# A change to a kernel

A Trainium2 kernel in raw Bass. Each change is traced through the code before it is run; then its result is given, and at the end why.

## The inputs

From the reference program:

~~~python
kernel_name = 'mk_decoder_postln_d1_seqx_r4_4de6a4'
~~~

The reference program's inputs, by name, type and shape:

~~~text
x: float32 [4, 512, 512]
itok_BxS_13_99985: int32 [4, 512]
ctx_2048: float32 [4, 512, 512]
L0_attn_Wq: float32 [512, 512]
L0_attn_Wk: float32 [512, 512]
L0_attn_Wv: float32 [512, 512]
L0_attn_Wo: float32 [512, 512]
L0_attn_Wg1: float32 [512, 32]
L0_attn_Wg2: float32 [32, 512]
L0_attn_norm_weight: float32 [512]
L0_ffn_gate_weight: float32 [128, 512]
L0_ffn_gate_up_proj: float32 [48, 384, 512]
L0_ffn_down_proj: float32 [48, 512, 192]
L0_ffn_old_to_new: int32 [128]
~~~

## The kernel

This version passes the check below. Parts that the changes do not touch are left out, as marked.

~~~python
from contextlib import ExitStack
import numpy as np
import concourse.bass as bass
from concourse import mybir
F32 = mybir.dt.float32
F32R = mybir.dt.float32r
BF16 = mybir.dt.bfloat16
F16 = mybir.dt.float16
I32 = mybir.dt.int32
U32 = mybir.dt.uint32
ALU = mybir.AluOpType
ACT = mybir.ActivationFunctionType
AX = mybir.AxisListType
P = 128
D = 512
KC = D // P
# ... lines 17 to 20 left out
H, HD = 16, 32
G = D // P
HG = P // HD
RANK = 32
LN_EPS, RMS_EPS = 1e-5, 1e-6
# ... lines 26 to 31 left out
OLD, E2, TOPK = 128, 48, 8
# ... lines 33 to 37 left out
GE = 8
# ... lines 39 to 43 left out
LAST = len(PIECES)
SPARE = 2 * P
ARENA = 75 * 256
HALVES = (slice(0, KC // 2), slice(KC // 2, KC))
# ... lines 48 to 54 stand in the diff
def pack_rows(arrays, parts):
    out = np.zeros((P, sum(int(np.prod(shape)) for _, _, shape in parts)), np.float32)
    at = 0
    for name, rows, shape in parts:
        n = int(np.prod(shape))
# ... lines 60 to 62 left out
def shape_constants():
    f = np.float32
    i = np.arange(P)
    lam = -(f(2.0) ** (f(-8.0) * (np.arange(H, dtype=f) + f(1)) / f(H))).astype(f)
    diff = (i[None, :] - i[:, None]).astype(f)
    decay = np.where(diff[:, None, :] >= 0, np.exp(lam[None, :, None] * np.maximum(diff, 0)[:, None, :]), 0).astype(f)
    dq = np.exp(lam[:, None] * (i[None, :].astype(f) + f(1)))
    dk = np.exp(lam[None, :] * (f(P - 1) - i[:, None].astype(f)))
    lam_c = np.exp(lam * f(P))
    theta = f(10000.0) ** (f(-2.0) * np.arange(HD // 2, dtype=f) / f(HD))
    ang = (np.arange(SEQ, dtype=f)[:, None] * theta[None, :].astype(f)).astype(f)
    cos, sin = np.cos(ang).astype(f), np.sin(ang).astype(f)
    cos2 = np.concatenate([cos, cos], 1).reshape(CH, P, HD).transpose(1, 0, 2)
    sin2 = np.concatenate([-sin, sin], 1).reshape(CH, P, HD).transpose(1, 0, 2)
    by_row = np.repeat(np.arange(HG), HD)
    dq_t = np.stack([dq[g * HG + by_row] for g in range(G)], 1)
    lam_t = np.stack([lam_c[g * HG + by_row] for g in range(G)], 1)
# ... lines 80 to 85 stand in the diff
        "n_iota": np.broadcast_to(np.arange(E2), (P, E2)),
        "ab_iota": np.broadcast_to(np.concatenate([np.arange(NA) + 1, np.arange(NBB)]), (P, NA + NBB)),
        "place_no": (2 * np.arange(HALF)[:, None] + np.arange(2 * GE)[None, :] % 2),
        "row_ids": (NT * i[:, None] + np.arange(NT)[None, :]),
        "spread": (np.arange(GE * NA)[:, None] % NA == np.arange(HALF)[None, :] // (NBB // 2)),
        "own_b": (np.arange(HALF)[:, None] % (NBB // 2) == np.arange(NBB // 2)[None, :]),
        "diag8": (np.arange(GE * NA)[:, None] // NA == np.arange(GE)[None, :]),
    }
    c = {k: np.ascontiguousarray(v, dtype=f) for k, v in c.items()}
    c["spare"] = (TOK + i[:, None] + P * (np.arange(SLOT_T)[None, :] % 2)).astype(np.int32)
    return c
def build(nc, d):
    with ExitStack() as ctx:
        def sb(name, shape, dt=F32):
            return ctx.enter_context(nc.sbuf_tensor(name, shape, dt))
        def sem(name):
            return ctx.enter_context(nc.semaphore(name))
        def sem2(name):
            return [sem(name + "_even"), sem(name + "_odd")]
        def unpack(name, parts):
            pack = sb(name, [P, sum(int(np.prod(shape)) for _, _, shape in parts)])
            packs[name] = pack
            views, at = [], 0
            for _, rows, shape in parts:
                n = int(np.prod(shape))
                part = pack[0:rows, at:at + n]
                if len(shape) == 2:
                    part = part.rearrange("p (a b) -> p a b", b=shape[1])
                views.append(part)
                at += n
            return views
        packs = {}
        def whole(t):
            return t[(slice(None),) * len(t.shape)]
        arena = sb("arena", [P, ARENA])
        cut = [0]
        def take(name, shape, dt=F32):
            words = int(np.prod(shape[1:])) * mybir.dt.size(dt) // 4
            at, cut[0] = cut[0], cut[0] + (words + 7) // 8 * 8
            assert cut[0] <= ARENA, (name, cut[0])
            part = arena[0:shape[0], at:at + words]
            if dt != F32:
                part = part.bitcast(dt)
            axes = "abcd"[:len(shape) - 1]
            if len(axes) == 1:
                return part
            return part.rearrange(f"p ({' '.join(axes)}) -> p {' '.join(axes)}", **dict(zip(axes[1:], shape[2:])))
        x1_d = nc.dram_tensor("x1_rows", (TOK + SPARE, D), F32, kind="Internal").ap()
        x2_d = nc.dram_tensor("x2_rows", (TOK + SPARE, ROW), F32, kind="Internal").ap()
        y_d = nc.dram_tensor("y_rows", (TOK + SPARE, D), F32, kind="Internal").ap()
# ... lines 136 to 142 stand in the diff
        o_hi = sb("o_hi", [P, KC, P], F32R); o_lo = sb("o_lo", [P, KC, P], F32R)
        gatew = sb("gatew", [OLD, D])
        o2n_i = sb("o2n_i", [OLD, 1], I32)
        ones = sb("ones", [P, P])
        zero = sb("zero", [P, D])
        minus_half = sb("minus_half", [P, H])
        warm = sb("warm", [P, H])
        decay = take("decay", [P, H, P])
# ... lines 151 to 156 left out
        by_place = lambda z: z.rearrange("p (g j) t -> p j g t", j=HG)
        k_dec = take("k_dec", [P, 2, D])
        v = take("v", [P, 2, D])
        qT = take("qT", [P, G, P])
        q_decT = take("q_decT", [P, G, P])
        kT = take("kT", [P, G, P])
        weighted = take("weighted", [P, H, P])
        wg2 = sb("wg2", [KC * RANK, D])
        g1 = take("g1", [KC * RANK, P])
        tanh_gate = take("tanh_gate", [P, G, P])
        state = take("state", [P, 2, G, P])
        state_dec = take("state_dec", [P, G, P])
# ... lines 169 to 174 stand in the diff
        r1 = take("r1", [P, D])
        stat1 = take("stat1", [P, 6]); mv1 = take("mv1", [P, 2]); ve1 = take("ve1", [P, 1]); rstd1 = take("rstd1", [P, 1])
        x1o = sb("x1o", [P, 2, D])
        tok_i = sb("tok_i", [P, NT], I32)
# ... lines 179 to 207 left out
        router = sb("router", [P, KC, E2])
        o2n_f = sb("o2n_f", [OLD, 1])
        pick = sb("pick", [OLD, E2])
        kept_bias = sb("kept_bias", [P, E2])
# ... lines 212 to 261 left out
        with ExitStack() as until_c:
            w_hi = until_c.enter_context(nc.sbuf_tensor("w_hi", [P, 4, KC, D], F32R))
            w_lo = until_c.enter_context(nc.sbuf_tensor("w_lo", [P, 4, KC, D], F32R))
# ... lines 265 to 277 left out
        ps = ctx.enter_context(nc.psum_tensor("ps", [P, 8, 512], F32))
        PT, PX, PO, PM, PS = 0, 1, 2, 3, 4
# ... lines 280 to 284 left out
        setup = sem("setup"); zeroed = sem("zeroed"); sort_v = sem("sort_v"); sort_p = sem("sort_p")
        slot_sorted = sem("slot_sorted"); slots_cleared = sem("slots_cleared"); slots_named = sem("slots_named"); name_set = sem("name_set")
        rows_cleared = sem("rows_cleared")
        v_made = sem("v_made"); q_made = sem("q_made"); k_made = sem("k_made")
        v_copied = sem("v_copied")
        q_silu = sem("q_silu"); k_silu = sem("k_silu")
        q_r2 = sem("q_r2"); k_r2 = sem("k_r2")
        q_rotated = sem("q_rotated"); k_rotated = sem("k_rotated"); k_decayed = sem("k_decayed")
        q_turned = sem("q_turned"); k_turned = sem("k_turned")
        qT_copied = sem("qT_copied"); qT_decayed = sem("qT_decayed"); kT_copied = sem("kT_copied")
# ... lines 295 to 301 stand in the diff
        ve_made = sem("ve_made"); rstd_made = sem("rstd_made"); x1_made = sem("x1_made"); x1_kept = sem2("x1_kept")
        slot_token_in = sem("slot_token_in"); x1_got = sem2("x1_got")
        xg1_turned = sem("xg1_turned"); xg1_copied = sem("xg1_copied"); s_made = sem("s_made")
        s_silu = sem("s_silu"); h1_made = sem("h1_made"); h1_turned = sem("h1_turned"); h1_copied = sem("h1_copied")
# ... lines 306 to 309 left out
        pick_v = sem("pick_v"); flagged = sem("flagged"); flags_kept = sem2("flags_kept")
# ... lines 311 to 334 left out
        def last_of(b, c):
            return (b, c - 1) if c else (b - 1, CH - 1)
        def at_least(eng, s, n):
            if not (isinstance(n, int) and n <= 0):
                eng.wait_ge(s, n)
# ... lines 340 to 353 left out
        def experts(eng, step, between=None):
# ... lines 355 to 373 left out
        block = ctx.enter_context(nc.Block())
        @block.sync
        def _(sp):
# ... lines 377 to 380 left out
            sp.dma_start(whole(packs["sort_pack"]), d["sort_pack"]).then_inc(sort_in, 16)
# ... lines 382 to 384 left out
            sp.dma_start(whole(packs["attn_pack"]), d["attn_pack"]).then_inc(attn_in, 16)
            sp.dma_start(xT[:, 1], d["xT"][1]).then_inc(xT_in[1], 16)
            for i in range(KC):
                sp.dma_start(wg2[i * RANK:(i + 1) * RANK, :], d["wg2"]).then_inc(late_in, 16)
            sp.dma_start(whole(decay), d["decay"]).then_inc(late_in, 16)
# ... lines 390 to 393 left out
            sp.dma_start(gatew[:, :], d["gate_weight"]).then_inc(gate_in, 16)
# ... lines 395 to 410 left out
            def a_tile(b, c, first, last):
                t = 4 * b + c
                if not first and not last:
                    bn, cn = next_of(b, c)
                    sp.wait_ge(g1_made, t)
                    sp.dma_start(xT[:, cn % 2], d["xT"][bass.ds(t + 1, 1)].rearrange("a p k t -> (a p) k t")).then_inc(xT_in[cn % 2], 16)
                sp.dma_start(y2_d[bass.ds(P * t, P), :], zero[:, :]).then_inc(y_cleared, 16)
                if isinstance(t, int) and t == 1:
                    spare_rows()
                    sp.wait_ge(w_split, W_PARTS)
                    sp.dma_start(whole(raw), d["ctxw"]).then_inc(ctx_in, 16)
# ... lines 422 to 439 left out
            sp.dma_start(whole(flag_rows), flags_d[0:TOK, :].rearrange("(p j) n -> p j n", j=NT)).then_inc(flags_in, 16)
# ... lines 441 to 468 left out
        @block.tensor
        def _(pe):
            def three_passes(out, a_hi, a_lo, b_hi, b_lo, low=None, between=None):
                for i, (lhs, rhs) in enumerate(((a_hi, b_hi), (a_hi, b_lo), (a_lo, b_hi))):
                    if low and i == 2:
                        pe.wait_ge(*low)
                    for k in range(KC):
                        m = pe.matmul(out, lhs[:, k, :], rhs[:, k, :], start=(i == 0 and k == 0), stop=(i == 2 and k == KC - 1))
# ... lines 477 to 493 stand in the diff
                at_least(pe, add_cut, 3 * b + c)
                pe.wait_ge(xT_in[c % 2], 16 * (2 * b + c // 2 + 1))
                for k in range(KC):
                    m = pe.matmul(ps[k * RANK:(k + 1) * RANK, PM, 0:P], wg1[:, k, :], xT[:, c % 2, k, :], start=True, stop=True, skip_group_check=True)
                m.then_inc(g1_made, 1)
            def sum_squares(b, c):
                t = 4 * b + c
# ... lines 501 to 508 stand in the diff
                pe.wait_ge(read, times)
                for g in range(G):
                    m = pe.transpose(ps[:, PX, g * P:(g + 1) * P], r_wide[:, g * P:(g + 1) * P], eye[:, :])
                m.then_inc(r_turned, 1)
            def project_o(b, c, now, cuts, between=None):
# ... lines 514 to 519 left out
                three_passes(ps[:, PM, :], o_hi, o_lo, w_hi[:, 3], w_lo[:, 3], (oT_copied, t + 1), between).then_inc(wo_made, 1)
            def keep_warm(bank, times):
                for _ in range(times):
                    pe.matmul(ps[:, bank, 0:2 * P], ones[:, :], zero[:, 0:2 * P], start=True, stop=True)
            def pick_router():
                pe.wait_ge(pick_v, 2)
                pe.wait_ge(masked, G)
                for k in range(KC):
                    pe.matmul(ps[:, PS + 1, k * E2:(k + 1) * E2], gatew[:, k * P:(k + 1) * P], pick[:, :], start=True, stop=True)
                pe.matmul(ps[:, PS + 1, KC * E2:(KC + 1) * E2], ones[:, :], pick[:, :], start=True, stop=True).then_inc(sort_p, 1)
            def turn_q(t):
                pe.wait_ge(q_rotated, t + 1)
                at_least(pe, kT_copied, t)
                for g in range(G):
                    m = pe.transpose(ps[:, PT, g * P:(g + 1) * P], q_rot[:, g * P:(g + 1) * P], eye[:, :])
                m.then_inc(q_turned, 1)
            def turn_k(t):
# ... lines 537 to 539 left out
                for g in range(G):
                    m = pe.transpose(ps[:, PT, g * P:(g + 1) * P], k_rot[:, g * P:(g + 1) * P], eye[:, :])
                m.then_inc(k_turned, 1)
            def gate_high(t):
                pe.wait_ge(g1_copied, t + 1)
                for g in range(G):
                    m = pe.matmul(ps[:, PM, g * P:(g + 1) * P], wg2[:, g * P:(g + 1) * P], g1[:, :], start=True, stop=True)
                m.then_inc(gate_made, 1)
            def score(t):
                at_least(pe, masked, 4 * t)
                at_least(pe, ms_plus, t)
                pe.wait_ge(kT_copied, t + 1)
                for g in range(G):
                    for j in range(HG):
                        rows = slice(j * HD, (j + 1) * HD)
                        m = pe.matmul(ps[:, PS + j, g * P:(g + 1) * P], kT[rows, g, :], qT[rows, g, :], start=True, stop=True)
                m.then_inc(scored, 1)
            def own_values(c, t):
                pe.wait_ge(v_copied, t + 1)
                pe.wait_ge(masked, 4 * t + G)
                for g in range(G):
                    for j in range(HG):
                        h = g * HG + j
                        m = pe.matmul(ps[j * HD:(j + 1) * HD, PO, g * P:(g + 1) * P], v[:, c % 2, h * HD:(h + 1) * HD], weighted[:, h, :],
                                      start=(c == 0), stop=True, skip_group_check=True)
                m.then_inc(o_made, 1)
            def a_tile(b, c, first, last):
# ... lines 567 to 575 stand in the diff
                project_q(bn, cn)
                turn_k(t)
                if first:
                    pe.wait_ge(late_in, 16 * (KC + 2))
                gate_high(t)
                if not first:
                    turn_r(*last_of(b, c), q_silu, t + 2)
                if isinstance(t, int) and t == 1:
                    pe.wait_ge(pick_v, 4)
                score(t)
                if c < CH - 1:
# ... lines 587 to 589 left out
                    for g in range(G):
# ... lines 591 to 594 left out
                project_k(bn, cn)
                at_least(pe, o_gated, t)
                if c:
                    pe.wait_ge(st_new, 3 * b + c)
                def from_state(i):
                    if c and i % KC == 1 and i // KC < 3:
                        for g in range(4 * (i // KC) // 3, 4 * (i // KC + 1) // 3):
                            pe.matmul(ps[:, PO, g * P:(g + 1) * P], state[:, (c - 1) % 2, g, :], q_decT[:, g, :],
                                      start=(g == 0), stop=False, skip_group_check=True)
                if first:
                    pe.wait_ge(sort_v, 5)
                else:
                    project_o(*last_of(b, c), t, 3 * b + min(c + 1, 3), from_state)
                own_values(c, t)
            def first_project(n, part, bank, made):
                for i, (lhs, rhs) in enumerate(((x_hi, w_hi[:, n]), (x_hi, w_lo[:, n]), (x_lo, w_hi[:, n]))):
# ... lines 611 to 616 left out
                m.then_inc(made, 1)
            pe.wait_ge(x_high, 1)
            first_project(2, 0, PX, v_made)
            first_project(0, 2, PS + 2, q_made)
            first_project(1, 4, PS + 3, k_made)
# ... lines 622 to 625 left out
            pe.matmul(ps[:, PO, 64:64 + E1 * NT], ones[:, :], flat, start=True, stop=True).then_inc(sort_p, 1)
            pe.wait_ge(attn_in, 16)
            tiles_of_a(pe, a_tile, CH - 1)
            b, c, t = NB - 1, CH - 1, NT - 1
# ... lines 630 to 635 stand in the diff
            pe.wait_ge(zeroed, 1)
            pe.wait_ge(gate_sig, NT)
            keep_warm(PM, 4)
            turn_r(b, c - 1, k_silu, NT)
            pe.wait_ge(o_gated, t)
            pe.wait_ge(st_new, 3 * b + c)
            for g in range(G):
                pe.matmul(ps[:, PO, g * P:(g + 1) * P], state[:, (c - 1) % 2, g, :], q_decT[:, g, :], start=(g == 0), stop=False, skip_group_check=True)
# ... lines 644 to 649 stand in the diff
            project_o(b, c, t, 3 * NB)
            keep_warm(PT, 24)
            BT, BS, BH, BY, BX, BL = 0, 1, 3, 4, 6, (7, 5)
            def expert_of(j):
# ... lines 654 to 656 left out
            def turn_x(p, k, place):
                pe.wait_ge(x1_got[p], 16 * (k + 1))
                at_least(pe, xg1_copied, 2 * k + p)
                for q in range(KC):
                    m = pe.transpose(ps[:, BT, q * P:(q + 1) * P], x1g[:, place, q * P:(q + 1) * P], eye[:, :])
                m.then_inc(xg1_turned, 1)
            def up(j, p, k):
# ... lines 664 to 666 left out
                for half in range(2):
                    cols = slice(half * HALF_D, (half + 1) * HALF_D)
                    three_passes(ps[:, BS + half, 0:HALF_D], x_hi, x_lo, expert_part(w_hi, e)[:, :, cols], expert_part(w_lo, e)[:, :, cols],
                                 (xg1_copied, 2 * k + p + 1)).then_inc(s_made, 1)
            def turn_h(p, k, half):
                pe.wait_ge(h1_made, 2 * (2 * k + p) + half + 1)
                at_least(pe, h1_copied, 2 * k + p)
                for q in range(half * KC // 2, (half + 1) * KC // 2):
                    m = pe.transpose(ps[:, BH, q * P:(q + 1) * P], h1[:, q * P:(q + 1) * P], eye[:, :])
                if half:
                    m.then_inc(h1_turned, 1)
            def turn_x2(p, k, place):
                pe.wait_ge(x2_made, 2 * k + p + 1)
                at_least(pe, x2T_copied, 2 * k + p)
                for q in range(KC):
                    m = pe.transpose(ps[:, BX, q * P:(q + 1) * P], x2o[:, place, q * P:(q + 1) * P], eye[:, :])
                m.then_inc(x2_turned, 1)
            def route(p, k):
                pe.wait_ge(x2T_copied, 2 * k + p + 1)
                at_least(pe, routed, 2 * k + p - 1)
                for q in range(KC):
                    m = pe.matmul(ps[:, BL[p], 0:E2], x2T[:, q, :], router[:, q, :], start=(q == 0), stop=(q == KC - 1))
# ... lines 689 to 706 left out
            pe.wait_ge(o_gated, NT)
# ... lines 708 to 717 left out
            def ahead_of(ns, bank, made):
                pe.wait_ge(tab_v, 2 * made)
# ... lines 720 to 732 left out
            def between(g, m):
# ... lines 734 to 737 left out
            first, second = slice(0, GE), slice(GE, E2)
# ... lines 739 to 780 left out
            def c_expert(n, p, k, left, slot, turn):
                first, last = is_first(n), left == 0
# ... lines 783 to 785 left out
                if not first:
# ... lines 787 to 789 left out
            experts(pe, c_expert, between)
            c_down(1, E2 // 2 - 1)
        @block.scalar
        def _(act):
            def copy_v(b, c):
                t = 4 * b + c
                act.wait_ge(v_made, t + 1)
                if not (isinstance(t, int) and t < 2):
                    act.wait_ge(o_made, t - 1)
                act.activation(v[:, c % 2, :], ps[:, PX, :], ACT.Copy).then_inc(v_copied, 1)
            def silus(b, c, which, bank=PX):
                t = 4 * b + c
                buf, made, done, free = ((q_act, q_made, q_silu, q_rotated), (k_act, k_made, k_silu, k_rotated))[which]
                act.wait_ge(made, t + 1)
                at_least(act, free, t)
                act.activation(buf[:, :], ps[:, bank, :], ACT.Silu).then_inc(done, 1)
            def copy_q(t):
                act.wait_ge(q_turned, t + 1)
                act.activation(whole(qT), ps[:, PT, :].rearrange("p (g t) -> p g t", g=G), ACT.Copy).then_inc(qT_copied, 1)
# ... lines 809 to 814 stand in the diff
            def gate(t):
                act.wait_ge(gate_made, t + 1)
                at_least(act, o_gated, t)
                act.activation(whole(tanh_gate), ps[:, PM, :].rearrange("p (g t) -> p g t", g=G), ACT.Tanh, scale=0.5).then_inc(gate_sig, 1)
            def high_o(t):
                act.wait_ge(o_normed, t + 1)
                at_least(act, wo_made, t)
                act.activation(whole(o_hi), whole(normed), ACT.Copy).then_inc(o_high, 1)
            def square(t):
                act.wait_ge(o_gated, t + 1)
                at_least(act, ms_made, t)
                act.activation(whole(squares), whole(gated), ACT.Square).then_inc(squared, 1)
            def a_tile(b, c, first, last):
# ... lines 828 to 833 stand in the diff
                    spread_r(*last_of(b, c))
                silus(bn, cn, 0)
                copy_k(t)
                gate(t)
                if not first:
                    high_o(t - 1)
                silus(bn, cn, 1)
                if first:
                    high_wo()
                if split_ahead(b, c):
                    high_x(*next_of(bn, cn))
                square(t)
            def spread_r(b, c):
# ... lines 847 to 849 left out
                act.activation(r_wide[:, :].rearrange("p (h i) -> p h i", h=H), rms_inv[:, :].unsqueeze(2).to_broadcast([P, H, HD]),
                               ACT.Copy).then_inc(r_spread, 1)
            def high_x(b, c):
# ... lines 853 to 855 left out
                act.activation(whole(x_hi), xT[:, c % 2], ACT.Copy).then_inc(x_high, 1)
            def high_wo():
                act.wait_ge(wo_in, 16)
                act.wait_ge(attn_in, 16)
                for k in range(KC):
                    m = act.activation(w_hi[:, 3, k, :], raw[:, 3, k, :], ACT.Copy, scale=nw[:, k:k + 1])
                m.then_inc(w_high, 1)
            def high_ctx(e):
                act.activation(w_hi[:, e], raw[:, e], ACT.Copy).then_inc(w_high, 1)
# ... lines 865 to 867 left out
            for at, n in enumerate((2, 0, 1)):
                for i, half in enumerate(HALVES):
                    act.wait_ge(weights_in[2 * at + i], 16)
                    act.activation(w_hi[:, n, half], raw[:, n, half], ACT.Copy).then_inc(w_high, 1)
            copy_v(0, 0)
            silus(0, 0, 0, PS + 2)
            silus(0, 0, 1, PS + 3)
            high_x(0, 1)
# ... lines 876 to 881 stand in the diff
            act.wait_ge(ctx_in, 16)
            act.wait_ge(k_made, NT)
            high_ctx(0)
# ... lines 885 to 890 stand in the diff
            high_ctx(2)
            act.wait_ge(wo_made, NT)
            high_ctx(E1 - 1)
            BT, BS, BH, BX = 0, 1, 3, 6
            def high_x1(p, k):
                act.wait_ge(xg1_turned, 2 * k + p + 1)
                at_least(act, s_made, 2 * (2 * k + p))
                act.activation(whole(x_hi).rearrange("p k t -> p (k t)"), ps[:, BT, :], ACT.Copy).then_inc(x_high, 1)
# ... lines 899 to 904 left out
            def copy_x2(p, k):
                act.wait_ge(x2_turned, 2 * k + p + 1)
                act.activation(whole(x2T).rearrange("p k t -> p (k t)"), ps[:, BX, :], ACT.Copy).then_inc(x2T_copied, 1)
# ... lines 908 to 910 left out
            def b_tile(j, p, k, left, place):
                act.wait_ge(h1_turned, 2 * k + p + 1)
                at_least(act, y1_made, 2 * k + p)
                act.activation(whole(o_hi).rearrange("p k t -> p (k t)"), ps[:, BH, :], ACT.Copy).then_inc(o_high, 1)
# ... lines 915 to 929 left out
            def copy_x(p, k):
                act.wait_ge(c_turned[p], k + 1)
                act.activation(xgT[:, p, 0:2, :], ps[:, CT, 0:2 * CAP].rearrange("p (q s) -> p q s", q=2), ACT.Copy)\
                   .then_inc(c_copied, 1)
            def scale_y(p, k):
# ... lines 935 to 937 left out
                act.activation(ye[:, p, 0, :], ps[0:HALF, CY, :], ACT.Copy, scale=w_col[:, p, 0:1]).then_inc(y_scaled[p], 1)
            def c_expert(n, p, k, left, slot, turn):
                first, last = is_first(n), left == 0
# ... lines 941 to 944 left out
                act.activation(wdn_hi[p][P // 2:P, 1, :], wdn_rest[slot], ACT.Copy).then_inc(dn_high, 1)
# ... lines 946 to 954 left out
                act.activation(hc_hi[P // 2:P, p, :], h_c[P // 2:P, p, :], ACT.Copy).then_inc(h_high, 1)
# ... lines 956 to 970 left out
        def _(dve):
            dve.memset(ones[:, :], 1.0).then_inc(setup, 1)
# ... lines 973 to 984 left out
            def place_tokens():
                dve.wait_ge(sort_p, 1)
                dve.tensor_copy(whole(total).rearrange("p e j -> p (e j)"), ps[:, PO, 64:64 + E1 * NT]).then_inc(sort_v, 1)
                dve.tensor_copy(whole(rank).rearrange("p e j -> p (e j)"), ps[:, PO, 0:E1 * NT]).then_inc(sort_v, 1)
                dve.wait_ge(sort_v, 5)
                for e in range(E1):
                    m = dve.tensor_tensor_scan(cum[:, e, :], ones[:, 0:NT], total[:, e, :], 0.0, ALU.mult, ALU.add)
                m.then_inc(sort_v, 1)
                dve.wait_ge(sort_v, 6)
                for e in range(E1):
                    m = dve.tensor_scalar(lot[:, e, :], tile_no[:, 0:NT], float(P), cum[:, e, NT - 1:NT], ALU.mult, ALU.is_lt)
                m.then_inc(sort_v, 1)
                dve.tensor_tensor(whole(rank), whole(rank), whole(cum), ALU.add).then_inc(sort_v, 1)
                dve.wait_ge(sort_v, 8)
                dve.tensor_reduce(tiles[:, :], whole(lot), AX.X, ALU.add).then_inc(sort_v, 1)
                dve.tensor_tensor(whole(rank), whole(rank), whole(total), ALU.subtract).then_inc(sort_v, 1)
                dve.wait_ge(sort_v, 10)
                dve.tensor_tensor_scan(tiles_cum[:, :], ones[:, 0:E1], tiles[:, :], 0.0, ALU.mult, ALU.add).then_inc(sort_v, 1)
# ... lines 1003 to 1006 left out
                dve.tensor_scalar(start[:, :], start[:, :], float(P), None, ALU.mult).then_inc(sort_v, 1)
                for e in range(1, E1 - 1):
                    dve.wait_ge(sort_v, 13 + (e > 1))
                    dve.scalar_tensor_tensor(eid_f[:, :], tile_no[:, :], tiles_cum[:, e:e + 1], eid_f[:, :], ALU.is_ge, ALU.add)\
# ... lines 1011 to 1013 left out
                for e in range(E1):
                    m = dve.scalar_tensor_tensor(rank[:, e, :], rank[:, e, :], start[:, e:e + 1], onehot[:, e, :], ALU.add, ALU.mult)
                m.then_inc(sort_v, 1)
                dve.wait_ge(sort_v, 17)
                dve.tensor_reduce(dest[:, :], whole(rank).rearrange("p e j -> p j e"), AX.X, ALU.add).then_inc(sort_v, 1)
# ... lines 1019 to 1024 left out
                dve.scalar_tensor_tensor(dest_i[:, :], row_i[:, :], float(SLOT_T), slot_i[:, :], ALU.mult, ALU.add).then_inc(sort_v, 1)
                dve.tensor_copy(ids_i[:, :], ids[:, :]).then_inc(sort_v, 1)
            def pick_rows():
                dve.wait_ge(gate_in, 32)
                dve.tensor_copy(o2n_f[:, :], o2n_i[:, :]).then_inc(pick_v, 1)
                dve.wait_ge(pick_v, 1)
                dve.tensor_scalar(pick[:, :], n_iota[:, :], o2n_f[:, 0:1], None, ALU.is_equal).then_inc(pick_v, 1)
            def keep_router():
                dve.wait_ge(sort_p, 2)
                dve.tensor_copy(whole(router).rearrange("p k n -> p (k n)"), ps[:, PS + 1, 0:KC * E2]).then_inc(pick_v, 1)
                dve.tensor_scalar(kept_bias[:, :], ps[:, PS + 1, KC * E2:(KC + 1) * E2], -1.0, -NEG, ALU.add, ALU.mult).then_inc(pick_v, 1)
            def turns(b, c, which):
                t = 4 * b + c
                x, r1_, r2_, done, second, rotated = (
                    (q_act, rot1_q, rot2_q, q_silu, q_r2, q_rotated),
                    (k_act, rot1_k, rot2_k, k_silu, k_r2, k_rotated))[which]
                dve.wait_ge(done, t + 1)
                at_least(dve, rotated, t)
                dve.tensor_tensor(r1_[:, :].rearrange("p (h i) -> p h i", h=H), x[:, :].rearrange("p (h i) -> p h i", h=H),
                                  cos[:, c, :].unsqueeze(1).to_broadcast([P, H, HD]), ALU.mult)
                xv = x[:, :].rearrange("p (h a i) -> p h a i", a=2, i=HD // 2)
                rv = r2_[:, :].rearrange("p (h a i) -> p h a i", a=2, i=HD // 2)
                for a in range(2):
                    s = sin[:, c, a * HD // 2:(a + 1) * HD // 2].unsqueeze(1).to_broadcast([P, H, HD // 2])
                    m = dve.tensor_tensor(rv[:, :, a, :], xv[:, :, 1 - a, :], s, ALU.mult)
                m.then_inc(second, 1)
            def rotated_sum(b, c, which):
# ... lines 1052 to 1055 left out
                dve.wait_ge(two, t + 1)
                at_least(dve, turned, t)
                if which:
                    at_least(dve, k_decayed, 3 * b + c)
# ... lines 1060 to 1068 stand in the diff
                at_least(dve, oT_copied, t)
                dve.tensor_tensor(whole(normed), ps[:, PX, :].rearrange("p (g t) -> p g t", g=G), whole(gated), ALU.mult).then_inc(o_normed, 1)
            def low_o(b, c):
                t = 4 * b + c
                dve.wait_ge(o_high, t + 1)
                at_least(dve, wo_made, t)
                dve.tensor_tensor(whole(o_lo), whole(normed), whole(o_hi).bitcast(F32), ALU.subtract).then_inc(oT_copied, 1)
            def layer_norm1(b, c):
# ... lines 1077 to 1080 left out
                dve.tensor_tensor(r1[:, :], ps[:, PM, :], x_res[:, c % 2, :], ALU.add).then_inc(r1_made, 1)
# ... lines 1082 to 1087 left out
            def finish_x1(b, c):
# ... lines 1089 to 1091 left out
                dve.tensor_scalar(x1o[:, c % 2, :], r1[:, :], mv1[:, 0:1], rstd1[:, 0:1], ALU.subtract, ALU.mult).then_inc(x1_made, 1)
            def decay_q(t):
                dve.wait_ge(qT_copied, t + 1)
                dve.tensor_tensor(whole(q_decT), ps[:, PT, :].rearrange("p (g t) -> p g t", g=G), dq, ALU.mult)\
                   .then_inc(qT_decayed, 1)
            def mask(t):
                dve.wait_ge(scored, t + 1)
                for j in range(HG):
                    dve.tensor_tensor(by_place(weighted)[:, j], ps[:, PS + j, :].rearrange("p (g t) -> p g t", g=G), by_place(decay)[:, j],
                                      ALU.mult).then_inc(masked, 1)
            def gate_o(t):
                dve.wait_ge(o_made, t + 1)
                dve.wait_ge(gate_sig, t + 1)
                at_least(dve, o_normed, t)
                dve.scalar_tensor_tensor(whole(gated), whole(tanh_gate), 1.0, ps[:, PO, :].rearrange("p (g t) -> p g t", g=G), ALU.add, ALU.mult).then_inc(o_gated, 1)
            def a_tile(b, c, first, last):
                t = 4 * b + c
                bn, cn = next_of(b, c)
                decay_q(t)
                if not (isinstance(t, int) and t < 2):
                    finish_x1(*last_of(*last_of(b, c)))
                if not first:
# ... lines 1114 to 1121 left out
                if c < CH - 1:
# ... lines 1123 to 1125 left out
                    dve.tensor_tensor(whole(state_add), ps[:, PM, :].rearrange("p (g t) -> p g t", g=G),
                                      block_diag[:, :].unsqueeze(1).to_broadcast([P, G, P]), ALU.mult).then_inc(add_cut, 1)
                if not first:
                    low_o(*last_of(b, c))
                if c < CH - 1:
                    dve.wait_ge(add_cut, n + 1)
                    at_least(dve, o_made, t)
                    if c:
                        dve.wait_ge(st_decayed, 2 * b + c)
                        dve.tensor_tensor(state[:, c % 2], whole(state_add), whole(state_dec), ALU.add).then_inc(st_new, 1)
                    else:
                        dve.tensor_copy(state[:, c % 2], whole(state_add)).then_inc(st_new, 1)
# ... lines 1138 to 1148 left out
            def low_x(b, c):
                t = 4 * b + c
                dve.wait_ge(x_high, t + 1)
                dve.tensor_tensor(whole(x_lo), xT[:, c % 2], whole(x_hi).bitcast(F32), ALU.subtract).then_inc(x_split, 1)
# ... lines 1153 to 1164 left out
            for i, n in enumerate((2, 0, 1)):
                for h, half in enumerate(HALVES):
                    dve.wait_ge(w_high, 2 * i + h + 1)
                    dve.tensor_tensor(w_lo[:, n, half], raw[:, n, half], w_hi[:, n, half].bitcast(F32), ALU.subtract).then_inc(w_split, 1)
# ... lines 1169 to 1198 left out
            def hidden(p, k, half):
# ... lines 1200 to 1203 left out
                dve.tensor_tensor(h1[:, cols], ps[:, BS + half, 0:HALF_D], s_act[:, cols], ALU.mult).then_inc(h1_made, 1)
            def route(p, k):
# ... lines 1206 to 1208 left out
                dve.tensor_tensor(logits[:, :], ps[:, BL[p], 0:E2], kept_bias[:, :], ALU.add).then_inc(router_v, 1)
# ... lines 1210 to 1215 left out
                dve.tensor_scalar(neg_max[:, :], top8[:, 0:1], -0.25, None, ALU.mult).then_inc(router_v, 1)
            def low_h(p, k):
                dve.wait_ge(o_high, NT + 2 * k + p + 1)
                dve.tensor_tensor(whole(o_lo).rearrange("p k t -> p (k t)"), ps[:, BH, :],
                                  whole(o_hi).bitcast(F32).rearrange("p k t -> p (k t)"), ALU.subtract).then_inc(h1_copied, 1)
            def low_x1(p, k):
                dve.wait_ge(x_high, NT + 2 * k + p + 1)
                dve.tensor_tensor(whole(x_lo).rearrange("p k t -> p (k t)"), ps[:, BT, :],
                                  whole(x_hi).bitcast(F32).rearrange("p k t -> p (k t)"), ALU.subtract).then_inc(xg1_copied, 1)
            def route_weights(p, k, place):
# ... lines 1226 to 1232 left out
                dve.tensor_scalar(es1[:, :], es[:, :], -1.0, 1.0, ALU.mult, ALU.add).then_inc(rstep, 1)
# ... lines 1234 to 1236 left out
                dve.scalar_tensor_tensor(expo[:, :], es[:, :], 1.0, es_inv[:, :], ALU.add, ALU.mult).then_inc(rstep, 1)
                dve.wait_ge(rstep, r0 + 3)
                dve.tensor_tensor(expo2[:, :], expo[:, :], expo[:, :], ALU.mult).then_inc(rstep, 1)
# ... lines 1240 to 1245 left out
                dve.tensor_scalar(x2o[:, place, D:ROW], chosen[:, :], w_inv[:, 0:1], None, ALU.mult).then_inc(routed, 1)
            def b_tile(j, p, k, left, place):
# ... lines 1248 to 1256 left out
                dve.tensor_tensor(r2[:, :], ps[:, BY, :], x1g[:, place, :], ALU.add).then_inc(r2_made, 1)
# ... lines 1258 to 1270 left out
                dve.tensor_scalar(x2o[:, place, 0:D], r2[:, :], mv2[:, 0:1], rstd2[:, 0:1], ALU.subtract, ALU.mult).then_inc(x2_made, 1)
# ... lines 1272 to 1278 left out
            def mask_table(done, size=GE):
                dve.wait_ge(tab_made, done + 1)
                at_least(dve, tab_spread, done)
                dve.tensor_tensor(tab[0:size * NA, 0:size, :], ps[0:size * NA, 6, 0:size * NBB].rearrange("r (n b) -> r n b", n=size),
                                  diag8[0:size * NA, 0:size].unsqueeze(2).to_broadcast([size * NA, size, NBB]), ALU.mult).then_inc(tab_masked, 1)
            def cut_table(done, n0, size=GE):
                dve.wait_ge(tab_spread, done + 1)
                dve.tensor_tensor(own[:, 0:size, :].rearrange("r n (b h) -> r n b h", h=2),
                                  ps[0:HALF, 7, 0:size * NBB].rearrange("r (n b h) -> r n b h", n=size, h=2),
                                  own_b[:, :].unsqueeze(1).unsqueeze(3).to_broadcast([HALF, size, NBB // 2, 2]), ALU.mult).then_inc(tab_step, 1)
                dve.wait_ge(tab_step, 3 * done + 1)
                dve.tensor_reduce(at_place[:, 0:2 * size].rearrange("r (n h) -> r n h", h=2),
                                  own[:, 0:size, :].rearrange("r n (b h) -> r n h b", h=2), AX.X, ALU.add).then_inc(tab_step, 1)
                dve.wait_ge(tab_step, 3 * done + 2)
                dve.scalar_tensor_tensor(spare_place[:, 0:2 * size], at_place[:, 0:2 * size], 0.0, place_no[:, 0:2 * size],
                                         ALU.is_equal, ALU.mult).then_inc(tab_step, 1)
                dve.wait_ge(tab_step, 3 * done + 3)
                dve.scalar_tensor_tensor(place_token[:, bass.ds(2 * n0, 2 * size)], at_place[:, 0:2 * size], float(TOK), spare_place[:, 0:2 * size],
                                         ALU.add, ALU.add).then_inc(place_made, 1)
# ... lines 1298 to 1303 left out
            dve.tensor_scalar(ids_h[:, :], row_ids[:, :], -float(TOK), None, ALU.add).then_inc(c_half, 1)
            dve.wait_ge(c_half, 2)
            def so_far(ns, done):
                dve.tensor_scalar(sel_t[:, ns, :], flag_rows[:, :, ns].rearrange("p j n -> p n j"), 0.5, None, ALU.is_ge).then_inc(tab_v, 1)
                dve.wait_ge(tab_v, done + 1)
                dve.tensor_tensor_scan(sel_so_far[:, ns, :].rearrange("p n j -> p (n j)"), same_expert[:, ns, :].rearrange("p n j -> p (n j)"),
                                       sel_t[:, ns, :].rearrange("p n j -> p (n j)"), 0.0, ALU.mult, ALU.add).then_inc(tab_v, 1)
                dve.wait_ge(tab_v, done + 2)
            def places(ns, bank, done):
                size = ns.stop - ns.start
                dve.wait_ge(pos_made, bank + 1)
                dve.tensor_tensor(count[:, ns, :], sel_so_far[:, ns, :], ps[:, bank, ns].unsqueeze(2).to_broadcast([P, size, NT]), ALU.add).then_inc(tstep, 1)
                dve.wait_ge(tstep, done + 1)
                dve.scalar_tensor_tensor(place_i[:, ns, :], count[:, ns, :], float(NBB - 1), sel_t[:, ns, :], ALU.add, ALU.mult).then_inc(tstep, 1)
# ... lines 1318 to 1336 left out
            def hot_ids(done, n0=0, size=GE):
                dve.wait_ge(hot_parts, done + 1)
                dve.tensor_tensor(hot_id[:, :, n0:n0 + size, :].rearrange("p j n a -> p j (n a)"),
                                  hot_a[:, :, n0:n0 + size, :].rearrange("p j n a -> p j (n a)"),
                                  ids_h[:, :].unsqueeze(2).to_broadcast([P, NT, size * NA]), ALU.mult).then_inc(hot_made, 1)
            def between(g, m):
# ... lines 1343 to 1355 left out
            first, second = slice(0, GE), slice(GE, E2)
# ... lines 1357 to 1381 left out
            def scale_y(p, k):
# ... lines 1383 to 1385 left out
                dve.tensor_scalar(ye[:, p, 1, :], ps[0:HALF, CY + 1, :], w_col[:, p, 1:2], None, ALU.mult).then_inc(y_scaled[p], 1)
            def c_expert(n, p, k, left, slot, turn):
                first, last = is_first(n), left == 0
# ... lines 1389 to 1394 left out
                dve.tensor_tensor(h_a[:, p, :], ps[:, CG, CAP:2 * CAP], g_a[:, :], ALU.mult).then_inc(h_made, 1)
                dve.wait_ge(g_made, 2 * (2 * k + p) + 2)
                dve.tensor_tensor(h_c[HI, p, :], ps[HI, CG + 1, 0:CAP], g_c[HI, :], ALU.mult).then_inc(h_made, 1)
# ... lines 1398 to 1415 left out
            def shift_of(q):
                js = slice(*PIECES[q])
                dve.wait_ge(rstd_made, NT + SLOT_T + q + 1)
                dve.scalar_tensor_tensor(shift3[:, js], mv3[:, js, 0], -1.0, rstd3[:, js], ALU.mult, ALU.mult).then_inc(shift_made, 1)
            for q in range(LAST):
# ... lines 1421 to 1423 left out
                dve.tensor_tensor(y_all[:, lo, :], y_all[:, lo, :], y2_all[:, lo, :], ALU.add).then_inc(r3_made, 1)
# ... lines 1425 to 1436 left out
                dve.tensor_scalar(ve3[:, lo:hi], mv3[:, lo:hi, 1], LN_EPS, None, ALU.add).then_inc(ve_made, 1)
# ... lines 1438 to 1441 left out
        def _(pool):
            pool.memset(minus_half[:, :], -0.5).then_inc(setup, 1)
            def decay_k(b, c):
                pool.wait_ge(k_rotated, 4 * b + c + 1)
                at_least(pool, add_made, 3 * b + max(c - 1, 0))
                pool.tensor_tensor(k_dec[:, c % 2, :].rearrange("p (h i) -> p h i", h=H), k_rot[:, :].rearrange("p (h i) -> p h i", h=H),
                                   dk[:, :].unsqueeze(2).to_broadcast([P, H, HD]), ALU.mult).then_inc(k_decayed, 1)
            def rstd1_of(b, c):
# ... lines 1450 to 1452 left out
                pool.tensor_scalar(ve1[:, :], mv1[:, 1:2], 1.0, LN_EPS, ALU.mult, ALU.add).then_inc(ve_made, 1)
# ... lines 1454 to 1465 left out
            def a_tile(b, c, first, last):
                t = 4 * b + c
                bn, cn = next_of(b, c)
                if not first:
                    rms_of(*last_of(b, c))
                if 0 < c < CH - 1:
                    pool.wait_ge(st_new, 3 * b + c)
                    pool.tensor_tensor(whole(state_dec), state[:, (c - 1) % 2], lam[:, :].unsqueeze(2).to_broadcast([P, G, P]),
                                       ALU.mult).then_inc(st_decayed, 1)
# ... lines 1475 to 1482 left out
            def rms_of(b, c):
                t = 4 * b + c
                pool.wait_ge(ms_plus, t + 1)
                at_least(pool, r_spread, t)
                settle(pool)
                pool.tensor_tensor(rms_inv[:, :], ms_eps[:, :], minus_half[:, :], ALU.pow).then_inc(rms_made, 1)
# ... lines 1489 to 1521 left out
            def b_tile(j, p, k, left, place):
# ... lines 1523 to 1526 left out
                pool.tensor_scalar(ve2[:, :], mv2[:, 1:2], 1.0, LN_EPS, ALU.mult, ALU.add).then_inc(ve_made, 1)
# ... lines 1528 to 1560 left out
            def c_scatter(n, p, k):
# ... lines 1562 to 1566 left out
                for h in range(2):
                    pool.indirect_dma_start(out=y2_d if p and n < DUAL else y_d, out_offset=bass.IndirectOffsetOnAxis(ap=place_token[:, 2 * n + h:2 * n + h + 1].bitcast(U32), axis=0),
                                            in_=ye[:, p, h, :], in_offset=None, compute_op=ALU.add).then_inc(y_added[p], 16)
# ... lines 1570 to 1589 left out
            def last_sum(q):
# ... lines 1591 to 1593 left out
                pool.tensor_tensor(y_all[:, j, :], y_all[:, j, :], y2_all[:, j, :], ALU.add).then_inc(r3_too, 1)
# ... lines 1595 to 1635 left out
~~~

## The check

Each version is built for the chip and then run in the instruction-level simulator with its race detector on. The run must end, and the outputs must be finite and agree with the reference within bounds. A version can fail by a data race, a semaphore race, a deadlock, NaN or inf, wrong values, a read of memory that it has not written, or a refusal by the build. The simulator fills memory that was never written with NaN and refuses most reads of bytes that still belong to an earlier tile.

## Change 1, to the kernel above

~~~diff
--- before.py
+++ after.py
@@ -48,7 +48,7 @@
 NEG = -1e30
 TAKEN = -3e38
 ATTN_PACK = [("eye", P, (P,)), ("cos", P, (CH, HD)), ("sin", P, (CH, HD)), ("dk", P, (H,)), ("lam", P, (G,)), ("nw", P, (KC,)),
-             ("dq", P, (G, P)), ("block", P, (P,)), ("wg1", P, (KC, RANK))]
+             ("dq", P, (G, P)), ("block", P, (P,)), ("wg1", P, (KC, RANK)), ("heads", P, (HD,))]
 SORT_PACK = [("before", P, (P,)), ("ids", P, (NT,)), ("tile_no", P, (SLOT_T,)), ("n_iota", P, (E2,)),
              ("ab_iota", P, (NA + NBB,)), ("place_no", HALF, (2 * GE,)), ("diag8", GE * NA, (GE,)),
              ("row_ids", P, (NT,)), ("spread", GE * NA, (HALF,)), ("own_b", HALF, (NBB // 2,))]
@@ -80,6 +80,7 @@
     c = {
         "eye": np.eye(P), "decay": decay, "dq": dq_t, "dk": dk, "lam": lam_t, "cos": cos2, "sin": sin2,
         "block": (by_row[:, None] == by_row[None, :]),
+        "heads": (by_row[:, None] == np.arange(HD)[None, :]),
         "before": (i[:, None] < i[None, :]),
         "ids": (i[:, None] + P * np.arange(NT)[None, :]),
         "tile_no": np.broadcast_to(np.arange(SLOT_T), (P, SLOT_T)),
@@ -136,7 +137,7 @@
         y2_d = nc.dram_tensor("y2_rows", (TOK + SPARE, D), F32, kind="Internal").ap()
         token_of_slot_d = nc.dram_tensor("token_of_slot", (SLOTS, 1), I32, kind="Internal").ap()
         flags_d = nc.dram_tensor("flag_rows", (TOK + SPARE, E2), F32, kind="Internal").ap()
-        eye, cos, sin, dk, lam, nw, dq, block_diag, wg1 = unpack("attn_pack", ATTN_PACK)
+        eye, cos, sin, dk, lam, nw, dq, block_diag, wg1, heads = unpack("attn_pack", ATTN_PACK)
         before, ids, tile_no, n_iota, ab_iota, place_no, diag8, row_ids, spread, own_b = unpack("sort_pack", SORT_PACK)
         raw = sb("raw", [P, 4, KC, D])
         x_hi = sb("x_hi", [P, KC, P], F32R); x_lo = sb("x_lo", [P, KC, P], F32R)
@@ -169,6 +170,7 @@
         state_add = take("state_add", [P, G, P])
         gated = take("gated", [P, G, P])
         squares = take("squares", [P, G, P])
+        ms_rows = take("ms_rows", [P, P])
         ms_eps = take("ms_eps", [P, H]); rms_inv = take("rms_inv", [P, H])
         normed = take("normed", [P, G, P])
         r_wide = take("r_wide", [P, D])
@@ -295,7 +297,7 @@
         g1_made = sem("g1_made"); g1_copied = sem("g1_copied"); gate_made = sem("gate_made"); gate_sig = sem("gate_sig")
         scored = sem("scored"); masked = sem("masked")
         add_made = sem("add_made"); add_cut = sem("add_cut"); st_decayed = sem("st_decayed"); st_new = sem("st_new")
-        o_made = sem("o_made"); o_gated = sem("o_gated"); squared = sem("squared"); ms_made = sem("ms_made")
+        o_made = sem("o_made"); o_gated = sem("o_gated"); squared = sem("squared"); ms_made = sem("ms_made"); ms_copied = sem("ms_copied"); ms_turned = sem("ms_turned")
         ms_plus = sem("ms_plus"); rms_made = sem("rms_made"); o_normed = sem("o_normed")
         r_spread = sem("r_spread"); r_turned = sem("r_turned"); oT_copied = sem("oT_copied"); wo_made = sem("wo_made")
         r1_made = sem("r1_made"); stat_made = sem("stat_made"); mv_made = sem("mv_made")
@@ -477,17 +479,17 @@
                         if between:
                             between(i * KC + k)
                 return m
-            def project(n, made, read, times, b, c):
+            def project(n, made, read, times, b, c, between=None):
                 t = 4 * b + c
                 pe.wait_ge(x_split, t + 1)
                 at_least(pe, read, times)
-                three_passes(ps[:, PX, :], x_hi, x_lo, w_hi[:, n], w_lo[:, n]).then_inc(made, 1)
+                three_passes(ps[:, PX, :], x_hi, x_lo, w_hi[:, n], w_lo[:, n], between=between).then_inc(made, 1)
             def project_q(b, c):
                 project(0, q_made, v_copied, 4 * b + c + 1, b, c)
             def project_k(b, c):
                 project(1, k_made, q_silu, 4 * b + c + 1, b, c)
-            def project_v(b, c):
-                project(2, v_made, k_silu, 4 * b + c, b, c)
+            def project_v(b, c, between=None):
+                project(2, v_made, k_silu, 4 * b + c, b, c, between)
             def gate_low(b, c):
                 t = 4 * b + c
                 at_least(pe, r1_made, t - 1)
@@ -501,8 +503,12 @@
                 pe.wait_ge(squared, t + 1)
                 pe.wait_ge(masked, 4 * (t + 1))
                 for g in range(G):
-                    m = pe.matmul(ps[:, PS, g * HG:(g + 1) * HG], squares[:, g, :], block_diag[:, 0:P:HD], start=True, stop=True)
+                    m = pe.matmul(ps[g * HD:(g + 1) * HD, PS, 0:P], heads, squares[:, g, :], start=True, stop=True, skip_group_check=True)
                 m.then_inc(ms_made, 1)
+            def turn_sums(b, c):
+                t = 4 * b + c
+                pe.wait_ge(ms_copied, t + 1)
+                pe.transpose(ps[:, PS + 1, 0:P], ms_rows[:, :], eye[:, :]).then_inc(ms_turned, 1)
             def turn_r(b, c, read, times):
                 t = 4 * b + c
                 pe.wait_ge(r_spread, t + 1)
@@ -567,9 +573,12 @@
                 t = 4 * b + c
                 bn, cn = next_of(b, c)
                 turn_q(t)
-                project_v(bn, cn)
+                def sums_in_between(i):
+                    if i == 2 * KC - 1:
+                        sum_squares(*last_of(b, c))
+                project_v(bn, cn, None if first else sums_in_between)
                 if not first:
-                    sum_squares(*last_of(b, c))
+                    turn_sums(*last_of(b, c))
                 if isinstance(t, int) and t == 1:
                     pick_router()
                 gate_low(b, c)
@@ -630,6 +639,7 @@
             turn_q(t)
             sum_squares(b, c - 1)
             gate_low(b, c)
+            turn_sums(b, c - 1)
             turn_k(t)
             gate_high(t)
             score(t)
@@ -644,6 +654,7 @@
             own_values(c, t)
             keep_warm(PM, 4)
             sum_squares(b, c)
+            turn_sums(b, c)
             project_o(b, c - 1, t, 3 * NB)
             turn_r(b, c, o_normed, t)
             keep_warm(PT, 4)
@@ -809,6 +820,11 @@
             def copy_g1(t):
                 act.wait_ge(g1_made, t + 1)
                 act.activation(g1[:, :], ps[:, PM, 0:P], ACT.Copy).then_inc(g1_copied, 1)
+            def copy_sums(b, c):
+                t = 4 * b + c
+                act.wait_ge(ms_made, t + 1)
+                at_least(act, ms_turned, t)
+                act.activation(ms_rows[:, :], ps[:, PS, 0:P], ACT.Copy).then_inc(ms_copied, 1)
             def copy_k(t):
                 act.wait_ge(k_turned, t + 1)
                 act.activation(whole(kT), ps[:, PT, :].rearrange("p (g t) -> p g t", g=G), ACT.Copy).then_inc(kT_copied, 1)
@@ -828,6 +844,8 @@
                 t = 4 * b + c
                 bn, cn = next_of(b, c)
                 copy_q(t)
+                if not first:
+                    copy_sums(*last_of(b, c))
                 copy_v(bn, cn)
                 copy_g1(t)
                 if not first:
@@ -876,6 +894,7 @@
             tiles_of_a(act, a_tile, CH - 1)
             b, c, t = NB - 1, CH - 1, NT - 1
             copy_q(t)
+            copy_sums(b, c - 1)
             copy_g1(t)
             copy_k(t)
             gate(t)
@@ -885,6 +904,7 @@
             spread_r(b, c - 1)
             high_o(t - 1)
             square(t)
+            copy_sums(b, c)
             high_ctx(1)
             spread_r(b, c)
             high_o(t)
@@ -1060,9 +1080,10 @@
                 dve.tensor_tensor(out[:, :], r1_[:, :], r2_[:, :], ALU.add).then_inc(done, 1)
             def plus_eps(b, c):
                 t = 4 * b + c
-                dve.wait_ge(ms_made, t + 1)
+                dve.wait_ge(ms_turned, t + 1)
                 at_least(dve, rms_made, t)
-                dve.tensor_scalar(ms_eps[:, :], ps[:, PS, 0:H], 1.0 / HD, 4 * RMS_EPS, ALU.mult, ALU.add).then_inc(ms_plus, 1)
+                dve.tensor_scalar(ms_eps[:, :].rearrange("p (g j) -> p g j", g=G),
+                                  ps[:, PS + 1, 0:P].rearrange("p (g i) -> p g i", g=G)[:, :, 0:HG], 1.0 / HD, 4 * RMS_EPS, ALU.mult, ALU.add).then_inc(ms_plus, 1)
             def norm_o(b, c):
                 t = 4 * b + c
                 dve.wait_ge(r_turned, t + 1)
~~~

### Trace

1. The hunks in order.
 - `ATTN_PACK` gains `heads`, P x 32 fp32 (128 bytes per partition). `shape_constants` adds `by_row == arange(HD)`. `unpack` binds the new view last.
 - `take("ms_rows", [P, P])` adds 128 arena words.
 - Semaphores `ms_copied` and `ms_turned` are new.
 - `project` and `project_v` accept `between`.
 - `sum_squares` writes 32-partition strips of bank PS=4, columns 0:128. New `turn_sums` transposes `ms_rows` into bank PS+1=5, columns 0:128.
 - PE `a_tile` puts `sum_squares` inside `project_v` and `turn_sums` after it; the tail gets two `turn_sums`.
 - ACT gains `copy_sums` in `a_tile` and twice in the tail.
 - `plus_eps` waits on `ms_turned` and reads bank 5.

2. Is the arithmetic the same? `by_row` is 0..3 by blocks of 32 rows, so `heads` columns 0..3 select a head and columns 4..31 are zero. For g, lhsT `heads` [128,32] and rhs `squares[:, g, :]` [128,128] give [32,128]: row j<4 is the sum for head 4g+j, and the rest are zeros. Four strips fill all 128 partitions of bank 4. After the transpose, column 32g+j holds head 4g+j by token. The read `"p (g i) -> p g i"`, cut `[:, :, 0:HG]`, yields [P,4,4], which matches `ms_eps` regrouped as [P,4,4]. The values agree.

3. Are the operands legal? Outputs start at partitions 0, 32, 64, 96, the column tile positions the Trainium skill's tensor engine page names. Each output is 128 fp32 columns, inside one bank, and each strip is its own quadrant, so one `start=True` does not clear another strip's bits. ACT reads PSUM and writes SBUF; DVE has a single PSUM tensor input. `heads` comes in with the pack, and PE waits `attn_in, 16` before `tiles_of_a`. `ms_rows` is fully written by `copy_sums` before the transpose. This closes. Space growth is 128 bytes plus 512 bytes inside an asserted arena; the total cannot be formed because other `take` lines are left out.

4. Can the interleaving deadlock? At t=1, PE does `turn_q(1)` and enters `project_v`. At i=7 it waits `squared >= 1` and `masked >= 4`. `square(0)` is at the end of ACT's tile 0, needing `o_gated`, which needs `own_values` at the end of PE's tile 0. ACT's tile 1 then runs `copy_q(1)` (`q_turned` 2, already issued), then `copy_sums(0)` waiting `ms_made >= 1`, which comes from inside `project_v`. `copy_v` follows and needs the whole projection. PE's `turn_sums(0)` waits `ms_copied >= 1`, which ACT reaches without another PE step. No cycle. At a middle t the same counts shift by t. At the tail, `sum_squares(b, c-1)`, `gate_low`, `turn_sums` meet ACT's `copy_q`, `copy_sums`, `copy_g1`. The last `turn_sums(b, c)` needs `copy_sums(b, c)` after `square(t)`; the added lines give `ms_copied` NT. Each closes.

5. Can `ms_rows` or bank 4 be overwritten early? `copy_sums` for t has `at_least(act, ms_turned, t)`, so the previous transpose has read `ms_rows`. `sum_squares` waits `masked >= 4(t+1)`, so DVE has left banks 4..7. The following `score(t)` has `at_least(pe, ms_plus, t)`; `ms_plus` follows `ms_turned`, which follows `ms_copied`, so ACT's read of bank 4 and DVE's read of bank 5 precede scoring. Against `score`, both banks are closed.

6. Does anything else on PE write bank 5 between `turn_sums` and that `score`? At t=1, yes: `turn_sums(*last_of(b, c))` is followed at once by `pick_router()`. It writes `ps[:, PS + 1, k * E2:(k + 1) * E2]`: columns 0:192 for k=0..3 with E2=48, then 192:240. Columns 0:128 are exactly those the transpose has just filled and `plus_eps(0)` must read. Formerly the sums lay in bank 4 and the router pick in bank 5, so no order between them was needed.

7. Which waits stand between? `pick_router` has `pe.wait_ge(pick_v, 2)` and `pe.wait_ge(masked, G)`. `masked >= 4` concerns tile 0's mask and already held at `sum_squares(0)`. `pick_v` 2 comes from `pick_rows`, which waits only `gate_in, 32` and its own first step, neither tied to `ms_plus`. No wait on `ms_plus >= 1` precedes the matmuls; that wait sits later, in `score(1)`. On PE, `ms_turned` rises and the first router matmul can start while DVE is beginning `plus_eps(0)`.

8. Could DVE's program order close it? Only if `pick_rows` is called after `plus_eps(0)`; then `pick_v` 2 would follow the read. The call sites of `pick_rows` and `plus_eps` are in left-out lines. The printed lines give no other edge. `pick_rows` needs only data from DMAs, so it can be called before `plus_eps(0)`. `keep_router` waits `sort_p, 2`, after the matmuls, so it gives no order in the needed direction.

9. What would an unordered pair mean? The Trainium skill's PSUM page says a TensorE write and a VectorE read of one bank and quadrant at once raise a collision, even at disjoint columns. Here the bytes also overlap, so a late `plus_eps` would read router weights as mean squares. The race detector would meet the pair before any value check.

10. Are later uses of bank 5 safe? `BL = (7, 5)` in the next phase comes after the rms chain: `turn_r`, `norm_o`, `project_o` all depend on the last `ms_plus`. Closed.

11. Weighing: arithmetic, operands, the handshake and scoring all close. The open place is tile 1, `pick_router` against `plus_eps(0)` in bank 5, with no printed wait ordering them and only an unseen DVE order able to save it. The forecast is a data race on that bank.

Verdict before the run: it fails with a data race (chance of passing: 35 in 100).

### Result

The version produced NaN or inf.

~~~text
NonfiniteError: arena has 16928 nan elements, 25.830078125%
~~~

## Trying a fix

Steps 6 and 7 found this overlap. The 16928 NaN elements of `arena` are exactly 529 values times `HD` = 32, so likely `rms_inv`, which `spread_r` reads with each value repeated `HD` times: negative router weights from columns 0:128 of bank 5 reached `plus_eps(0)`, and `ALU.pow` with -0.5 made them NaN.

~~~diff
--- before.py
+++ after.py
@@ -509,5 +509,5 @@
                 t = 4 * b + c
                 pe.wait_ge(ms_copied, t + 1)
-                pe.transpose(ps[:, PS + 1, 0:P], ms_rows[:, :], eye[:, :]).then_inc(ms_turned, 1)
+                pe.transpose(ps[:, PS, 0:P], ms_rows[:, :], eye[:, :]).then_inc(ms_turned, 1)
             def turn_r(b, c, read, times):
                 t = 4 * b + c
@@ -1084,5 +1084,5 @@
                 at_least(dve, rms_made, t)
                 dve.tensor_scalar(ms_eps[:, :].rearrange("p (g j) -> p g j", g=G),
-                                  ps[:, PS + 1, 0:P].rearrange("p (g i) -> p g i", g=G)[:, :, 0:HG], 1.0 / HD, 4 * RMS_EPS, ALU.mult, ALU.add).then_inc(ms_plus, 1)
+                                  ps[:, PS, 0:P].rearrange("p (g i) -> p g i", g=G)[:, :, 0:HG], 1.0 / HD, 4 * RMS_EPS, ALU.mult, ALU.add).then_inc(ms_plus, 1)
             def norm_o(b, c):
                 t = 4 * b + c
~~~

The transpose returns to bank 4, which `pick_router` does not write, so no order against `plus_eps(0)` is needed. It may overwrite the strips because `ms_copied` follows their read, and `score` still waits on `ms_plus` before it reuses the bank. No wait is added, hence no new deadlock. The remaining risk is a fault hidden in later phases, likely in arena space that left-out lines reuse; a pass is expected. Chance of passing: 85 in 100.

The patched version passed the check.

The pass confirms that the overlap with `pick_router` was the fault, and the patch cures it: write and read both return to bank 4, `ms_copied` covers the strips' ACT read, and no wait is added. It gives up only separate banks for strips and transposed sums. That the NaN sat in `rms_inv`, and how the left-out lines order `plus_eps(0)`, stay unproven; the patched version was not run on a chip.

## Why change 1 failed

The rule is from the code: data in a PSUM bank needs every later writer of those columns held back until its reader is done, and no printed wait holds the matmuls of `pick_router` back until `ms_plus`; only `score` has that wait. Before the change the sums lay in `PS` and the picks in `PS + 1`. A chip could be harmed too: the sums can be overwritten before they are read, or the PE write can meet the DVE read, which the Trainium skill's PSUM page calls a collision.

The trace in hindsight. Steps 6 and 7 reached the place; step 8 stopped short, and the outcome went wrong in step 9. Step 9 says a late `plus_eps` "would read router weights as mean squares" and then assumes "The race detector would meet the pair before any value check", which the NaN message refutes. The sign was not followed: any weight under -1.28e-4 (`4 * RMS_EPS` times `HD`, negated) leaves `plus_eps` negative, and the `ALU.pow` in `rms_of` turns it into NaN.

Step 8 is right that `keep_router`'s `sort_p, 2` gives no order "in the needed direction", but it stops there. That same wait, if DVE meets it before `plus_eps`, orders the overwrite before the read: no race, and the wrong data every time. Step 11 then treated an unseen DVE order only as something that could save the kernel, though one order makes the damage certain. Whether that order held, or the NaN was simply met before a race, the pass of the patched version does not tell.

To carry over. When a result moves to another PSUM bank, list every writer of that bank up to its reader, one-off calls such as `pick_router` included. Then push the foreign values through the following arithmetic, for an overwrite that a wait orders before the read can show up as NaN or wrong values, but not as a race.
